# A change to a kernel

A Trainium2 kernel in Tile for eight cores. Each change is traced through the code before it is run; then its result is given, and at the end why.

## The inputs

From the reference program:

~~~python
kernel_name = 'mk_macaron_d1_jaxref_r8_fa618f'
_drawn_inputs = setup_float32
def setup_float32(seed: int=0):
    np.random.seed(seed)
    _w = jnp.asarray
    def _L0_attn_setup():
        import jax, jax.numpy as jnp
        import numpy as np
        EMBED_DIM = 128
        NUM_HEADS = 16
        HEAD_DIM = EMBED_DIM // NUM_HEADS
        KERNEL_SIZE = 64
        B, L = (2, 256)
        key = jax.random.key(0)
        ks = jax.random.split(key, 6)
        x = jax.random.normal(ks[0], (B, L, EMBED_DIM), dtype=jnp.float32)
        qkv_w = jax.random.normal(ks[1], (EMBED_DIM, 3 * EMBED_DIM), dtype=jnp.float32) / np.sqrt(EMBED_DIM)
        qkv_b = jnp.zeros((3 * EMBED_DIM,), dtype=jnp.float32)
        out_w = jax.random.normal(ks[2], (EMBED_DIM, EMBED_DIM), dtype=jnp.float32) / np.sqrt(EMBED_DIM)
        out_b = jnp.zeros((EMBED_DIM,), dtype=jnp.float32)
        proj = jax.random.normal(ks[3], (NUM_HEADS, HEAD_DIM, KERNEL_SIZE), dtype=jnp.float32) / np.sqrt(HEAD_DIM)
        return {'x': x, 'qkv_w': qkv_w, 'qkv_b': qkv_b, 'out_w': out_w, 'out_b': out_b, 'proj': proj}
    _L0_attn_in = _L0_attn_setup()
    def _L0_ffn_setup():
        import jax, jax.numpy as jnp
        import numpy as np
        B, S, D, F, E = (8, 128, 128, 512, 8)
        EPS = 1e-05
        key = jax.random.key(0)
        ks = jax.random.split(key, 4)
        s = 0.02
        return {'input_features': jax.random.normal(ks[0], (B, S, D), jnp.float32), 'centroids': jax.random.normal(ks[1], (E, D), jnp.float32) * 0.1, 'ln_g': jnp.ones((E, D), jnp.float32), 'ln_b': jnp.zeros((E, D), jnp.float32), 'w1': jax.random.normal(ks[2], (E, D, F), jnp.float32) * s, 'b1': jnp.zeros((E, F), jnp.float32), 'w2': jax.random.normal(ks[3], (E, F, D), jnp.float32) * s, 'b2': jnp.zeros((E, D), jnp.float32)}
    _L0_ffn_in = _L0_ffn_setup()
    _d = {'L0_attn_x': _L0_attn_in['x'], 'L0_attn_qkv_w': _L0_attn_in['qkv_w'], 'L0_attn_qkv_b': _L0_attn_in['qkv_b'], 'L0_attn_out_w': _L0_attn_in['out_w'], 'L0_attn_out_b': _L0_attn_in['out_b'], 'L0_attn_proj': _L0_attn_in['proj'], 'L0_ffn_centroids': _L0_ffn_in['centroids'], 'L0_ffn_ln_g': _L0_ffn_in['ln_g'], 'L0_ffn_ln_b': _L0_ffn_in['ln_b'], 'L0_ffn_w1': _L0_ffn_in['w1'], 'L0_ffn_b1': _L0_ffn_in['b1'], 'L0_ffn_w2': _L0_ffn_in['w2'], 'L0_ffn_b2': _L0_ffn_in['b2']}
    _x0 = _d['L0_attn_x']
    _d['L0_attn_x'] = jax.random.normal(jax.random.fold_in(jax.random.key(0), 1), (2, 1024, 128), dtype=_x0.dtype)
    del _x0
    return _d
def setup_float32(seed=0):
    import zlib
    import numpy as np
    out = dict(_drawn_inputs(seed))
    spreads = {'L0_attn_qkv_b': (0.0, 0.1),
     'L0_attn_out_b': (0.0, 0.1),
     'L0_ffn_ln_g': (1.0, 0.6),
     'L0_ffn_ln_b': (0.0, 2.0),
     'L0_ffn_b1': (0.0, 0.558),
     'L0_ffn_b2': (0.0, 0.1)}
    factors = {}
    for name, (base, spread) in spreads.items():
        noise = np.random.default_rng([zlib.crc32(name.encode()), seed]).standard_normal(out[name].shape)
        drawn = base * np.exp(spread * noise) if base else spread * noise
        out[name] = jnp.asarray(drawn.astype(out[name].dtype))
    for name, factor in factors.items():
        out[name] = (out[name] * factor).astype(out[name].dtype)
    return out
def setup_inputs():
    return {k: jnp.asarray(v).astype(jnp.bfloat16) for k, v in setup_float32(0).items()}
~~~

## The kernel

This version passes the check below. Lines that stand in the diff are not repeated here, as marked.

~~~python
from concourse import mybir
import concourse.bass as bass
BF = mybir.dt.bfloat16
# ... lines 4 to 9 stand in the diff
    return {"L0_attn_x": (("core_a"), ("core_b", "hbm"), None)}
def kernel(tc, ins, outs):
    nc = tc.nc
    v, act, pe, pool, sp = nc.vector, nc.scalar, nc.tensor, nc.gpsimd, nc.sync
    out = outs[0]
    X = ins["L0_attn_x"]
    with (
        tc.sbuf_pool(name="c", bufs=1) as cp,
        tc.sbuf_pool(name="w", bufs=1) as wp,
        tc.sbuf_pool(name="h", bufs=4) as hp,
        tc.sbuf_pool(name="s", bufs=2) as wk,
# ... lines 21 to 35 stand in the diff
        w2 = wp.tile([128, 8, 4, 128], BF, name="w2")
        qkvw = wp.tile([128, 384], BF, name="qkvw")
        def ldw(lo, hi):
# ... lines 39 to 46 stand in the diff
        act.preload_act_table_set("natural_log_exp_and_others")
        wz = cp.tile([128, 128], BF, name="wz")
        v.memset(wz[:], 0.0)
        ident = cp.tile([128, 128], BF, name="ident")
# ... lines 51 to 153 stand in the diff
                        pe.matmul(ps[:], h[:, c, t * 128:(t + 1) * 128], w2[:, e, c, :], start=(c == 0), stop=(c == 3))
                    if e == 7:
# ... lines 156 to 259 stand in the diff
            b = (j // 4) * 4
            if j > b:
                pool.memset(tbl[:, j, b:j], 1.0)
        wsel = cp.tile([128, 8], F32, name="wsel")
# ... lines 264 to 276 stand in the diff
        pool.tensor_tensor(cb[:], smT[:, 8:16], smT[:, 0:8], A.subtract)
        pool.tensor_scalar(cb[:], cb[:], 1.0 / 128, None, A.mult)
# ... lines 279 to 286 stand in the diff
        rr = wk.tile([128, 2], F32, name="arr")
        nb = wk.tile([128, 2], F32, name="anb")
        zb = wk.tile([128, 2, 128], BF, name="azb")
        for t in range(2):
            v.bn_stats(st[:, t, :], x2[:, t, :])
            v.bn_aggr(mv[:, t, :], st[:, t, :])
# ... lines 293 to 300 stand in the diff
            pe.transpose(pz[:, t, :], zb[:, t, :], ident[:])
        act.copy(zT[:].rearrange("p k t -> p t k"), pz[:])
# ... lines 303 to 324 stand in the diff
        for t in range(2):
            for p in range(8):
                rhs = va[:, t, 2 * p:2 * p + 2, :].rearrange("p h d -> p (h d)")
                pe.matmul(psS[:, 18 * p:18 * p + 18], kf[:, t, 128 * p:128 * p + 128], rhs,
                          start=False, stop=(t == 1), skip_group_check=True)
        for p in range(8):
            rhs = va[:, 0, 2 * p:2 * p + 2, :].rearrange("p h d -> p (h d)")
            pe.matmul(ps0[:, 18 * p:18 * p + 18], kf[:, 0, 128 * p:128 * p + 128], rhs, start=True, stop=True)
        send = wp.tile([128, 144], BF, name="send")
        every = wp.tile([128, 8, 144], BF, name="every")
        bm = bmask[:].rearrange("p a b c -> p (a b c)")
        v.tensor_tensor(send[:], psS[:], bm, A.mult)
        s0 = wp.tile([128, 144], BF, name="s0")
        with tc.collective(replica_groups=[list(range(8))], shared_outs=[every[:]], sems=1) as cc:
            (rsem,) = cc.sems
# ... lines 340 to 396 stand in the diff
            pj = pa.tile([128, 128], F32, name="pj", tag="acc")
# ... lines 398 to 414 stand in the diff
            inc = cc.remote_dma_broadcast_einops(alls[:].rearrange("p r t f -> p r (t f)"), x4[:].rearrange("p t f -> p (t f)"),
                                                 remote_sem=rsem, repeat="R p f -> S p R f")
            cc.wait_inc(rsem, inc, acquire=[alls[:]])
        o = out[:, :, :].flatten().rearrange("(r p f) -> p r f", r=8, p=128)
        af = alls[:].rearrange("p r t f -> p r (t f)")
        sp.dma_start(out=o[:, 0:4], in_=af[:, 0:4])
        act.dma_start(out=o[:, 4:8], in_=af[:, 4:8])
~~~

## The check

Each version is built for the chip and then run in the instruction-level simulator with its race detector on. The run must end, and the outputs must be finite and agree with the reference within bounds. A version can fail by a data race, a semaphore race, a deadlock, NaN or inf, wrong values, a read of memory that it has not written, or a refusal by the build. The simulator fills memory that was never written with NaN and refuses most reads of bytes that still belong to an earlier tile. Tile gives a tile its slot at its first write; tiles of one tag take their slots in the order in which the code first writes them, while other ready work may be reordered; a deadlock over slots is found when the kernel is built.

## Change 1, to the kernel above

~~~diff
--- before.py
+++ after.py
@@ -4,6 +4,7 @@
 F32 = mybir.dt.float32
 A = mybir.AluOpType
 AF = mybir.ActivationFunctionType
+ET = mybir.EngineType
 EPS = 1e-5
 BIG = 3.0e38
 def input_shard_spec():
@@ -21,15 +22,20 @@
         tc.psum_pool(name="big", bufs=4) as pb,
         tc.psum_pool(name="acc", bufs=2) as pa,
         tc.psum_pool(name="tp", bufs=2) as pt,
+        tc.manual_schedule(engines={ET.PE, ET.DVE, ET.Activation}),
     ):
         def big():
             return pb.tile([128, 512], F32, name="big", tag="big")
+        def warm(n, rhs, lhs=None):
+            ps = big()
+            for _ in range(n):
+                pe.matmul(ps[:, 0:128], wz[:], rhs, start=True, stop=True)
         x0 = wp.tile([128, 2, 128], BF, name="x0")
         sp.dma_start(out=x0[:].rearrange("p t f -> p (t f)"), in_=X[:, :, :].flatten().rearrange("(p f) -> p f", p=128))
         sm = wp.tile([24, 128], BF, name="sm")
         act.dma_start(out=sm[0:8, :], in_=ins["L0_ffn_ln_g"][:, :])
+        act.dma_start(out=sm[16:24, :], in_=ins["L0_ffn_centroids"][:, :])
         sp.dma_start(out=sm[8:16, :], in_=ins["L0_ffn_ln_b"][:, :])
-        act.dma_start(out=sm[16:24, :], in_=ins["L0_ffn_centroids"][:, :])
         b1r = wp.tile([8, 512], BF, name="b1r")
         sp.dma_start(out=b1r[:], in_=ins["L0_ffn_b1"][:, :])
         w1 = wp.tile([128, 8, 512], BF, name="w1")
@@ -39,8 +45,8 @@
             sp.dma_start(out=w1[:, lo:hi, :], in_=ins["L0_ffn_w1"][lo:hi, :, :].rearrange("e d f -> d e f"))
             sp.dma_start(out=w2[:, lo:hi, :, :], in_=ins["L0_ffn_w2"][lo:hi, :, :].rearrange("e (p c) d -> p e c d", c=4))
         ldw(0, 1)
+        ldw(1, 2)
         sp.dma_start(out=qkvw[:], in_=ins["L0_attn_qkv_w"][:, :])
-        ldw(1, 2)
         ldw(2, 4)
         ldw(4, 6)
         ldw(6, 8)
@@ -51,103 +57,133 @@
         v.memset(ident[:], 0.0)
         pool.affine_select(out=ident[:], in_=ident[:], compare_op=A.not_equal, fill=1.0, base=0,
                            pattern=[[-1, 128]], channel_multiplier=1)
+        one1 = cp.tile([128, 1], F32, name="one1")
+        v.memset(one1[:], 1.0)
+        hm = cp.tile([128, 4, 4], BF, name="hm")
+        v.memset(hm[:], 1.0)
         inv128 = cp.tile([1, 128], BF, name="inv128")
         v.memset(inv128[:], 1.0 / 128)
         ones = cp.tile([1, 128], BF, name="ones")
         v.memset(ones[:], 1.0)
-        zrow = cp.tile([1, 288], BF, name="zrow")
+        zrow = cp.tile([1, 144], BF, name="zrow")
         v.memset(zrow[:], 0.0)
-        one1 = cp.tile([128, 1], F32, name="one1")
-        v.memset(one1[:], 1.0)
-        cen = cp.tile([128, 128], BF, name="cen")
-        v.tensor_scalar(cen[:], ident[:], 1.0, -1.0 / 128, A.mult, A.add)
-        hm = cp.tile([128, 16], BF, name="hm")
-        v.memset(hm[:], 1.0)
-        pool.affine_select(out=hm[:], in_=hm[:], compare_op=A.is_ge, fill=0.0, base=0,
-                           pattern=[[-8, 16]], channel_multiplier=1)
-        pool.affine_select(out=hm[:], in_=hm[:], compare_op=A.is_ge, fill=0.0, base=7,
-                           pattern=[[8, 16]], channel_multiplier=-1)
         proj = wp.tile([128, 64], BF, name="proj")
         pool.dma_start(out=proj[:], in_=ins["L0_attn_proj"][:, :, :].rearrange("h d m -> (h d) m"))
         qkvb = wp.tile([128, 2], BF, name="qkvb")
         pool.dma_start(out=qkvb[:], in_=ins["L0_attn_qkv_b"][0:256].rearrange("(t p) -> p t", p=128))
         b2 = wp.tile([8, 128], BF, name="b2")
         pool.dma_start(out=b2[:], in_=ins["L0_ffn_b2"][:, :])
-        def warm(n, rhs):
-            pw0 = pb.tile([128, 512], F32, name="big", tag="big")
-            for _ in range(n):
-                pe.matmul(pw0[:, 0:128], wz[:], rhs, start=True, stop=True)
-        warm(38, wz[:])
+        pool.affine_select(out=hm[:], in_=hm[:], compare_op=A.is_ge, fill=0.0, base=0,
+                           pattern=[[-32, 4], [-8, 4]], channel_multiplier=1)
+        pool.affine_select(out=hm[:], in_=hm[:], compare_op=A.is_ge, fill=0.0, base=7,
+                           pattern=[[32, 4], [8, 4]], channel_multiplier=-1)
         smT = wp.tile([128, 24], F32, name="smT")
         smC = wp.tile([128, 8], BF, name="smC")
         Ch = wp.tile([128, 8], BF, name="Ch")
         Cl = wp.tile([128, 8], BF, name="Cl")
         b1f = wp.tile([128, 4, 8], F32, name="b1f")
         W1s = wp.tile([128, 8, 4, 128], BF, name="W1s")
-        def ffn(x, xo, folded):
-            st = wk.tile([128, 2, 6], F32, name="st")
-            mv = wk.tile([128, 2, 2], F32, name="mv")
-            vv = wk.tile([128, 2, 2], F32, name="vv")
-            rr = wk.tile([128, 2, 2], F32, name="rr")
-            nb = wk.tile([128, 2], F32, name="nb")
-            zb = wk.tile([128, 2, 128], BF, name="zb")
-            for t in range(2):
-                v.bn_stats(st[:, t, :], x[:, t, :])
-                v.bn_aggr(mv[:, t, :], st[:, t, :])
-            v.tensor_scalar(vv[:, 0, :], mv[:, :, 1], 1.0 + EPS, EPS * EPS, A.mult, A.add)
-            v.tensor_scalar(vv[:, 1, :], mv[:, :, 1], EPS, None, A.add)
-            vf, rf = vv[:].rearrange("p a b -> p (a b)"), rr[:].rearrange("p a b -> p (a b)")
-            act.activation(rf, vf, AF.Ln)
-            act.activation(rf, rf, AF.Exp, scale=-0.5)
-            pz = pt.tile([128, 2, 128], BF, name="pz", tag="tp")
-            for t in range(2):
-                if folded:
-                    v.scalar_tensor_tensor(nb[:, t:t + 1], mv[:, t, 0:1], rr[:, 0, t:t + 1], one1[:], A.mult, A.subtract)
-                    v.tensor_scalar(zb[:, t, :], x[:, t, :], rr[:, 0, t:t + 1], nb[:, t:t + 1], A.mult, A.subtract)
-                else:
-                    v.tensor_scalar(zb[:, t, :], x[:, t, :], mv[:, t, 0:1], rr[:, 0, t:t + 1], A.subtract, A.mult)
-                pe.transpose(pz[:, t, :], zb[:, t, :], ident[:])
-            zT = wk.tile([128, 256], BF, name="zT")
-            pzf = pz[:].rearrange("p t k -> p (t k)")
-            if folded:
-                act.copy(zT[:], pzf)
-                xe = [zT] * 8
-            else:
-                xe = [wk.tile([128, 256], BF, name=f"xe{e}", tag=f"xe{e}") for e in range(8)]
-                act.activation(xe[0][:], pzf, AF.Identity, scale=smT[:, 0:1], bias=smT[:, 8:9])
-                v.tensor_copy(zT[:], pzf)
-                v.tensor_scalar(xe[1][:], zT[:], smT[:, 1:2], smT[:, 9:10], A.mult, A.add)
-                for e in range(2, 8):
-                    pool.tensor_scalar(xe[e][:], zT[:], smT[:, e:e + 1], smT[:, 8 + e:9 + e], A.mult, A.add)
-            paff = pt.tile([128, 2, 8], F32, name="paff", tag="tp")
-            for t in range(2):
-                pe.matmul(paff[:, t, :], zT[:, 128 * t:128 * t + 128], Ch[:], start=True, stop=False)
-                pe.matmul(paff[:, t, :], zT[:, 128 * t:128 * t + 128], Cl[:], start=False, stop=True)
-            mx = wk.tile([128, 2, 8], F32, name="mx")
-            sc = wk.tile([128, 2, 8], F32, name="sc")
-            scb = wk.tile([128, 2, 8], BF, name="scb")
-            al = wk.tile([128, 2], F32, name="al")
-            ha = wk.tile([128, 2], F32, name="ha")
-            nr = wk.tile([128, 2], F32, name="nr")
-            hr = wk.tile([128, 2], F32, name="hr")
-            hb = wk.tile([128, 2], F32, name="hb")
-            base = wk.tile([128, 2, 128], F32, name="base")
-            v.scalar_tensor_tensor(nr[:], vv[:, 0, :], -1.0, rr[:, 0, :], A.mult, A.mult)
-            v.tensor_tensor(nr[:], nr[:], rr[:, 1, :], A.mult)
-            v.tensor_scalar(hr[:], rr[:, 1, :], 0.5, 1.0, A.mult, A.add)
-            v.scalar_tensor_tensor(hb[:], mv[:, :, 0], 0.5, rr[:, 1, :], A.mult, A.mult)
-            for t in range(2):
-                v.max(mx[:, t, :], paff[:, t, :])
-            for t in range(2):
-                act.activation(al[:, t:t + 1], mx[:, t, 0:1], AF.Exp, scale=nr[:, t:t + 1])
-            v.tensor_scalar(ha[:], al[:], 2.0, 2.0, A.mult, A.add)
-            v.reciprocal(ha[:], ha[:])
-            for t in range(2):
-                v.tensor_scalar(sc[:, t, :], paff[:, t, :], mx[:, t, 0:1], ha[:, t:t + 1], A.is_equal, A.mult)
-            for t in range(2):
-                v.tensor_scalar(base[:, t, :], x[:, t, :], hr[:, t:t + 1], hb[:, t:t + 1], A.mult, A.subtract)
-            cur = [base[:, t, :] for t in range(2)]
-            def down(e, h):
+        cen = cp.tile([128, 128], BF, name="cen")
+        class Ffn:
+            def stats(s, x):
+                s.x = x
+                s.st = wk.tile([128, 2, 6], F32, name="st")
+                s.mv = wk.tile([128, 2, 2], F32, name="mv")
+                s.vv = wk.tile([128, 2, 2], F32, name="vv")
+                s.rr = wk.tile([128, 2, 2], F32, name="rr")
+                for t in range(2):
+                    v.bn_stats(s.st[:, t, :], x[:, t, :])
+                for t in range(2):
+                    v.bn_aggr(s.mv[:, t, :], s.st[:, t, :])
+                v.tensor_scalar(s.vv[:, 0, :], s.mv[:, :, 1], 1.0 + EPS, EPS * EPS, A.mult, A.add)
+                v.tensor_scalar(s.vv[:, 1, :], s.mv[:, :, 1], EPS, None, A.add)
+                vf, rf = s.vv[:].rearrange("p a b -> p (a b)"), s.rr[:].rearrange("p a b -> p (a b)")
+                act.activation(rf, vf, AF.Ln)
+                act.activation(rf, rf, AF.Exp, scale=-0.5)
+            def norm(s, folded):
+                x, mv, rr = s.x, s.mv, s.rr
+                nb = wk.tile([128, 2], F32, name="nb")
+                zb = wk.tile([128, 2, 128], BF, name="zb")
+                s.pz = pt.tile([128, 2, 128], BF, name="pz", tag="tp")
+                for t in range(2):
+                    if folded:
+                        v.scalar_tensor_tensor(nb[:, t:t + 1], mv[:, t, 0:1], rr[:, 0, t:t + 1], one1[:], A.mult, A.subtract)
+                        v.tensor_scalar(zb[:, t, :], x[:, t, :], rr[:, 0, t:t + 1], nb[:, t:t + 1], A.mult, A.subtract)
+                    else:
+                        v.tensor_scalar(zb[:, t, :], x[:, t, :], mv[:, t, 0:1], rr[:, 0, t:t + 1], A.subtract, A.mult)
+                    pe.transpose(s.pz[:, t, :], zb[:, t, :], ident[:])
+                s.pzf = s.pz[:].rearrange("p t k -> p (t k)")
+                s.zT = wk.tile([128, 256], BF, name="zT")
+            def route_mm(s):
+                s.paff = pt.tile([128, 2, 8], F32, name="paff", tag="tp")
+                for t in range(2):
+                    pe.matmul(s.paff[:, t, :], s.zT[:, 128 * t:128 * t + 128], Ch[:], start=True, stop=False)
+                    pe.matmul(s.paff[:, t, :], s.zT[:, 128 * t:128 * t + 128], Cl[:], start=False, stop=True)
+            def route_pre(s):
+                s.nr = wk.tile([128, 2], F32, name="nr")
+                hr = wk.tile([128, 2], F32, name="hr")
+                hb = wk.tile([128, 2], F32, name="hb")
+                s.base = wk.tile([128, 2, 128], F32, name="base")
+                v.scalar_tensor_tensor(s.nr[:], s.vv[:, 0, :], -1.0, s.rr[:, 0, :], A.mult, A.mult)
+                v.tensor_tensor(s.nr[:], s.nr[:], s.rr[:, 1, :], A.mult)
+                v.tensor_scalar(hr[:], s.rr[:, 1, :], 0.5, 1.0, A.mult, A.add)
+                v.scalar_tensor_tensor(hb[:], s.mv[:, :, 0], 0.5, s.rr[:, 1, :], A.mult, A.mult)
+                for t in range(2):
+                    pool.tensor_scalar(s.base[:, t, :], s.x[:, t, :], hr[:, t:t + 1], hb[:, t:t + 1], A.mult, A.subtract)
+                s.cur = [s.base[:, t, :] for t in range(2)]
+            def route_max(s):
+                s.mx = wk.tile([128, 2, 8], F32, name="mx")
+                s.al = wk.tile([128, 2], F32, name="al")
+                for t in range(2):
+                    v.max(s.mx[:, t, :], s.paff[:, t, :])
+                for t in range(2):
+                    act.activation(s.al[:, t:t + 1], s.mx[:, t, 0:1], AF.Exp, scale=s.nr[:, t:t + 1])
+            def route_sel(s):
+                s.sc = wk.tile([128, 2, 8], F32, name="sc")
+                ha = wk.tile([128, 2], F32, name="ha")
+                v.tensor_scalar(ha[:], s.al[:], 2.0, 2.0, A.mult, A.add)
+                v.reciprocal(ha[:], ha[:])
+                for t in range(2):
+                    v.tensor_scalar(s.sc[:, t, :], s.paff[:, t, :], s.mx[:, t, 0:1], ha[:, t:t + 1], A.is_equal, A.mult)
+                s.scb = wk.tile([128, 2, 8], BF, name="scb")
+                v.tensor_copy(s.scb[:], s.sc[:])
+            def bias_a(s):
+                s.poh = pt.tile([8, 2, 128], BF, name="poh", tag="tp")
+                for t in range(2):
+                    pe.transpose(s.poh[:, t, :], s.scb[:, t, :], ident[:])
+                s.ohT = wk.tile([8, 2, 128], BF, name="ohT")
+                v.tensor_copy(s.ohT[:], s.poh[:])
+            def bias_b(s):
+                pb2 = pt.tile([128, 2, 128], F32, name="pb2", tag="tp")
+                for t in range(2):
+                    pe.matmul(pb2[:, t, :], s.ohT[:, t, :], b2[:], start=True, stop=True)
+                for t in range(2):
+                    o = wk.tile([128, 128], F32, name="run", tag=f"run{t}")[:]
+                    v.tensor_tensor(o, pb2[:, t, :], s.cur[t], A.add)
+                    s.cur[t] = o
+            def up(s, e, folded, rhs, dve):
+                h = hp.tile([128, 4, 256], BF, name="h")
+                for k in range(2):
+                    ps = big()
+                    for cc in range(2):
+                        c = 2 * k + cc
+                        wl = W1s[:, e, c, :] if folded else w1[:, e, :].rearrange("p (j c) -> p c j", c=4)[:, c, :]
+                        pe.matmul(ps[:, cc * 256:(cc + 1) * 256], wl, rhs, start=True, stop=True)
+                    if folded:
+                        o = h[:, 2 * k:2 * k + 2, :].rearrange("p c k -> p (c k)")
+                        if 2 * k in dve:
+                            v.tensor_scalar(o, ps[:], 0.0, None, A.max)
+                        else:
+                            act.activation(o, ps[:], AF.Relu)
+                        continue
+                    for cc in range(2):
+                        c = 2 * k + cc
+                        if c in dve:
+                            v.tensor_scalar(h[:, c, :], ps[:, cc * 256:(cc + 1) * 256], b1f[:, c, e:e + 1], 0.0, A.add, A.max)
+                        else:
+                            act.activation(h[:, c, :], ps[:, cc * 256:(cc + 1) * 256], AF.Relu, bias=b1f[:, c, e:e + 1])
+                return h
+            def down(s, e, h, xo):
                 for t in range(2):
                     ps = pa.tile([128, 128], F32, name="acc", tag="acc")
                     for c in range(4):
@@ -156,104 +192,86 @@
                         o = xo[:, t, :]
                     else:
                         o = wk.tile([128, 128], F32, name="run", tag=f"run{t}")[:]
-                    v.scalar_tensor_tensor(o, ps[:], sc[:, t, e:e + 1], cur[t], A.mult, A.add)
-                    cur[t] = o
-            prev = None
-            for e in range(8):
-                h = hp.tile([128, 4, 256], BF, name="h")
-                for k in range(2):
-                    ps = big()
-                    for cc in range(2):
-                        c = 2 * k + cc
-                        wl = W1s[:, e, c, :] if folded else w1[:, e, :].rearrange("p (j c) -> p c j", c=4)[:, c, :]
-                        pe.matmul(ps[:, cc * 256:(cc + 1) * 256], wl, xe[e][:], start=True, stop=True)
-                    if folded:
-                        o = h[:, 2 * k:2 * k + 2, :].rearrange("p c k -> p (c k)")
-                        if k == 0 or e in (0, 3, 6):
-                            act.activation(o, ps[:], AF.Relu)
-                        else:
-                            v.tensor_scalar(o, ps[:], 0.0, None, A.max)
-                        continue
-                    for cc in range(2):
-                        c = 2 * k + cc
-                        if c < 3:
-                            act.activation(h[:, c, :], ps[:, cc * 256:(cc + 1) * 256], AF.Relu, bias=b1f[:, c, e:e + 1])
-                        else:
-                            v.tensor_scalar(h[:, c, :], ps[:, cc * 256:(cc + 1) * 256], b1f[:, c, e:e + 1], 0.0, A.add, A.max)
-                if prev is not None:
-                    down(e - 1, prev)
-                prev = h
-                if e == 3:
-                    v.tensor_copy(scb[:], sc[:])
-                    poh = pt.tile([8, 2, 128], BF, name="poh", tag="tp")
-                    for t in range(2):
-                        pe.transpose(poh[:, t, :], scb[:, t, :], ident[:])
-                    ohT = wk.tile([8, 2, 128], BF, name="ohT")
-                    v.tensor_copy(ohT[:], poh[:])
-                    pb2 = pt.tile([128, 2, 128], F32, name="pb2", tag="tp")
-                    for t in range(2):
-                        pe.matmul(pb2[:, t, :], ohT[:, t, :], b2[:], start=True, stop=True)
-                    for t in range(2):
-                        o = wk.tile([128, 128], F32, name="run", tag=f"run{t}")[:]
-                        v.tensor_tensor(o, pb2[:, t, :], cur[t], A.add)
-                        cur[t] = o
-            down(7, prev)
-            warm(24, prev[:, 3, 0:128])
+                    v.scalar_tensor_tensor(o, ps[:], s.sc[:, t, e:e + 1], s.cur[t], A.mult, A.add)
+                    s.cur[t] = o
+        warm(24, wz[:])
+        f1 = Ffn()
+        f1.stats(x0)
         psm = pt.tile([128, 24], BF, name="psm", tag="tp")
         pe.transpose(psm[:], sm[:], ident[0:24, 0:24])
+        v.tensor_scalar(cen[:], ident[:], 1.0, -1.0 / 128, A.mult, A.add)
         v.tensor_copy(smT[:], psm[:])
         v.tensor_copy(smC[:], psm[:, 16:24])
         pcc = pt.tile([128, 8], F32, name="pcc", tag="tp")
         pe.matmul(pcc[:], cen[:], smC[:], start=True, stop=True)
-        v.tensor_copy(Ch[:], pcc[:])
-        v.tensor_tensor(Cl[:], pcc[:], Ch[:], A.subtract)
         pb1 = pt.tile([128, 4, 8], BF, name="pb1", tag="tp")
         for c in range(4):
             pe.transpose(pb1[:, c, :], b1r[:].rearrange("e (j c) -> e c j", c=4)[:, c, :], ident[0:8, 0:8])
         v.tensor_copy(b1f[:], pb1[:])
-        pw = pt.tile([128, 2, 128], BF, name="pw", tag="tp")
-        for k in range(2):
-            pe.transpose(pw[:, k, :], qkvw[:, k * 128:(k + 1) * 128], ident[:])
-        qb32 = wp.tile([128, 2], F32, name="qb32")
-        v.tensor_scalar(qb32[:], qkvb[:], 1.0 / 128, None, A.mult)
-        ssum = wp.tile([128, 2], F32, name="ssum")
-        v.tensor_reduce(ssum[:], pw[:], mybir.AxisListType.X, A.add)
-        v.scalar_tensor_tensor(qb32[:], ssum[:], -1.0 / 128, qb32[:], A.mult, A.add)
-        wT = wp.tile([128, 2, 128], BF, name="wT")
-        for k in range(2):
-            v.tensor_scalar(wT[:, k, :], pw[:, k, :], qb32[:, k:k + 1], None, A.add)
-        bd = wp.tile([128, 16, 64], BF, name="bd")
-        pool.tensor_tensor(bd[:], proj[:].unsqueeze(1).to_broadcast([128, 16, 64]),
-                           hm[:].unsqueeze(2).to_broadcast([128, 16, 64]), A.mult)
-        wqk = wp.tile([128, 2, 1024], BF, name="wqk")
-        for k in range(2):
-            for j in range(2):
-                ps = big()
-                pe.matmul(ps[:], wT[:, k, :], bd[:, 8 * j:8 * j + 8, :].rearrange("p h m -> p (h m)"), start=True, stop=True)
-                if j == 0:
-                    act.copy(wqk[:, k, 512 * j:512 * j + 512], ps[:])
-                else:
-                    v.tensor_copy(wqk[:, k, 512 * j:512 * j + 512], ps[:])
+        v.tensor_copy(Ch[:], pcc[:])
+        v.tensor_tensor(Cl[:], pcc[:], Ch[:], A.subtract)
+        f1.norm(False)
+        xe = [wk.tile([128, 256], BF, name=f"xe{e}", tag=f"xe{e}") for e in range(8)]
+        act.activation(xe[0][:], f1.pzf, AF.Identity, scale=smT[:, 0:1], bias=smT[:, 8:9])
+        v.tensor_copy(f1.zT[:], f1.pzf)
+        for e in range(2, 8):
+            pool.tensor_scalar(xe[e][:], f1.zT[:], smT[:, e:e + 1], smT[:, 8 + e:9 + e], A.mult, A.add)
+        v.tensor_scalar(xe[1][:], f1.zT[:], smT[:, 1:2], smT[:, 9:10], A.mult, A.add)
+        f1.route_pre()
         x2 = wp.tile([128, 2, 128], F32, name="x2")
-        ffn(x0, x2, False)
+        hh = {}
+        hh[0] = f1.up(0, False, xe[0][:], (3,))
+        f1.route_mm()
+        f1.route_max()
+        f1.route_sel()
+        for e in range(1, 8):
+            hh[e] = f1.up(e, False, xe[e][:], (2, 3) if e in (3, 6) else (3,))
+            f1.down(e - 1, hh[e - 1], x2)
+            if e == 2:
+                pw = pt.tile([128, 2, 128], BF, name="pw", tag="tp")
+                for k in range(2):
+                    pe.transpose(pw[:, k, :], qkvw[:, k * 128:(k + 1) * 128], ident[:])
+                qb32 = wp.tile([128, 2], F32, name="qb32")
+                hm4 = wp.tile([128, 4], F32, name="hm4")
+                ssum = wp.tile([128, 2], F32, name="ssum")
+                v.tensor_reduce(ssum[:], pw[:], mybir.AxisListType.X, A.add)
+                v.tensor_scalar(qb32[:], qkvb[:], 1.0 / 128, None, A.mult)
+                v.scalar_tensor_tensor(qb32[:], ssum[:], -1.0 / 128, qb32[:], A.mult, A.add)
+                v.tensor_reduce(hm4[:], hm[:].rearrange("p g j -> p j g"), mybir.AxisListType.X, A.add)
+            if e == 3:
+                wT = wp.tile([128, 2, 128], BF, name="wT")
+                for k in range(2):
+                    v.tensor_scalar(wT[:, k, :], pw[:, k, :], qb32[:, k:k + 1], None, A.add)
+                bd = wp.tile([128, 4, 64], BF, name="bd")
+                pool.tensor_tensor(bd[:], proj[:].unsqueeze(1).to_broadcast([128, 4, 64]),
+                                   hm4[:].unsqueeze(2).to_broadcast([128, 4, 64]), A.mult)
+            if e == 4:
+                f1.bias_a()
+            if e == 5:
+                f1.bias_b()
+        f1.down(7, hh[7], x2)
+        tri = cp.tile([128, 128], BF, name="tri")
+        pool.memset(tri[:], 1.0)
+        pool.affine_select(out=tri[:], in_=tri[:], compare_op=A.is_ge, fill=0.0, base=0,
+                           pattern=[[1, 128]], channel_multiplier=-1)
         neg = cp.tile([128, 4, 128], BF, name="neg")
         pool.memset(neg[:], 0.0)
         pool.affine_select(out=neg[:], in_=neg[:], compare_op=A.is_ge, fill=-BIG, base=0,
                            pattern=[[0, 4], [1, 128]], channel_multiplier=-1)
-        tri = cp.tile([128, 128], BF, name="tri")
-        pool.memset(tri[:], 1.0)
-        pool.affine_select(out=tri[:], in_=tri[:], compare_op=A.is_ge, fill=0.0, base=0,
-                           pattern=[[1, 128]], channel_multiplier=-1)
+        bmask = cp.tile([128, 8, 2, 9], BF, name="bmask")
+        pool.memset(bmask[:], 0.0)
+        pool.memset(bmask[0:64, :, 0, :], 1.0)
+        pool.memset(bmask[64:128, :, 1, :], 1.0)
+        va = cp.tile([128, 2, 16, 9], BF, name="va")
+        pool.memset(va[:], 1.0)
         vbr = wp.tile([1, 128], BF, name="vbr")
         pool.dma_start(out=vbr[:], in_=ins["L0_attn_qkv_b"][256:384].rearrange("(o p) -> o p", o=1))
         outw = wp.tile([128, 128], BF, name="outw")
         pool.dma_start(out=outw[:], in_=ins["L0_attn_out_w"][:, :])
         obr = wp.tile([1, 128], BF, name="obr")
         pool.dma_start(out=obr[:], in_=ins["L0_attn_out_b"][:].rearrange("(o p) -> o p", o=1))
-        bmask = cp.tile([128, 8, 2, 9], BF, name="bmask")
-        pool.memset(bmask[:], 0.0)
-        pool.memset(bmask[0:64, :, 0, :], 1.0)
-        pool.memset(bmask[64:128, :, 1, :], 1.0)
+        b1l = wp.tile([1, 4096], BF, name="b1l")
+        pool.dma_start(out=b1l[:], in_=ins["L0_ffn_b1"][:, :].rearrange("(o e) f -> o (e f)", o=1))
         tbl = cp.tile([128, 8, 8], F32, name="tbl")
         pool.memset(tbl[:], 0.0)
         for j in range(8):
@@ -264,13 +282,6 @@
         pid = pool.partition_id()
         pool.tensor_copy(wsel[:], tbl[:].rearrange("p a b -> p (a b)")[:, bass.ds(pid * 8, 8)])
         wI = cp.tile([128, 8, 128], BF, name="wI")
-        va = cp.tile([128, 2, 16, 9], BF, name="va")
-        pool.memset(va[:], 1.0)
-        wv = wp.tile([128, 128], BF, name="wv")
-        pv = pt.tile([128, 128], F32, name="pv", tag="tp")
-        pe.matmul(pv[:], cen[:], qkvw[:, 256:384], start=True, stop=False)
-        pe.matmul(pv[:], inv128[:], vbr[:], start=False, stop=True)
-        act.copy(wv[:], pv[:])
         pool.tensor_tensor(wI[:], ident[:].unsqueeze(1).to_broadcast([128, 8, 128]),
                            wsel[:].unsqueeze(2).to_broadcast([128, 8, 128]), A.mult)
         cb = wp.tile([128, 8], F32, name="cb")
@@ -279,8 +290,22 @@
         Me = wp.tile([128, 8, 128], BF, name="Me")
         for e in range(8):
             pool.tensor_scalar(Me[:, e, :], ident[:], smT[:, e:e + 1], cb[:, e:e + 1], A.mult, A.add)
-        b1l = wp.tile([1, 4096], BF, name="b1l")
-        pool.dma_start(out=b1l[:], in_=ins["L0_ffn_b1"][:, :].rearrange("(o e) f -> o (e f)", o=1))
+        wqk = wp.tile([128, 2, 1024], BF, name="wqk")
+        wqk_ps = []
+        for g in range(4):
+            ps = big()
+            wqk_ps.append(ps)
+            for k in range(2):
+                pe.matmul(ps[:, 256 * k:256 * k + 256], wT[32 * g:32 * g + 32, k, :],
+                          bd[32 * g:32 * g + 32, :, :].rearrange("p h m -> p (h m)"), start=True, stop=True)
+        pv = pt.tile([128, 128], F32, name="pv", tag="tp")
+        pe.matmul(pv[:], cen[:], qkvw[:, 256:384], start=True, stop=False)
+        pe.matmul(pv[:], inv128[:], vbr[:], start=False, stop=True)
+        wv = wp.tile([128, 128], BF, name="wv")
+        def wqk_evac(g):
+            act.copy(wqk[:, :, 256 * g:256 * g + 256], wqk_ps[g][:].rearrange("p (k m) -> p k m", k=2))
+        wqk_evac(0)
+        wqk_evac(1)
         st = wk.tile([128, 2, 6], F32, name="ast")
         mv = wk.tile([128, 2, 2], F32, name="amv")
         vv = wk.tile([128, 2], F32, name="avv")
@@ -293,8 +318,12 @@
         v.tensor_scalar(vv[:], mv[:, :, 1], EPS, None, A.add)
         act.activation(rr[:], vv[:], AF.Ln)
         act.activation(rr[:], rr[:], AF.Exp, scale=-0.5)
+        wqk_evac(2)
+        wqk_evac(3)
+        act.copy(wv[:], pv[:])
         pz = pt.tile([128, 2, 128], BF, name="pz", tag="tp")
         zT = wk.tile([128, 128, 2], BF, name="azT")
+        warm(12, hh[7][:, 3, 0:128])
         for t in range(2):
             v.scalar_tensor_tensor(nb[:, t:t + 1], mv[:, t, 0:1], rr[:, t:t + 1], one1[:], A.mult, A.subtract)
             v.tensor_scalar(zb[:, t, :], x2[:, t, :], rr[:, t:t + 1], nb[:, t:t + 1], A.mult, A.subtract)
@@ -303,22 +332,28 @@
         zTf = zT[:].rearrange("p k t -> p (k t)")
         pvv = pt.tile([128, 2, 128], F32, name="pvv", tag="tp")
         kf = wp.tile([128, 2, 1024], BF, name="kf")
-        n = 0
-        def relu(o, i):
-            nonlocal n
-            if n % 2 == 0:
+        def relu(on_act, o, i):
+            if on_act:
                 act.activation(o, i, AF.Relu)
             else:
                 v.tensor_scalar(o, i, 0.0, None, A.max)
-            n += 1
         for t in range(2):
             pe.matmul(pvv[:, t, :], zTf[:, 128 * t:128 * t + 128], wv[:], start=True, stop=True)
+        v.tensor_copy(va[:, :, :, 0:8], pvv[:].rearrange("p t (h d) -> p t h d", d=8))
         for t in range(2):
             for j in range(2):
                 ps = big()
                 pe.matmul(ps[:], zTf[:, 128 * t:128 * t + 128], wqk[:, 1, 512 * j:512 * j + 512], start=True, stop=True)
-                relu(kf[:, t, 512 * j:512 * j + 512], ps[:])
-        v.tensor_copy(va[:, :, :, 0:8], pvv[:].rearrange("p t (h d) -> p t h d", d=8))
+                relu(j == 0, kf[:, t, 512 * j:512 * j + 512], ps[:])
+        fT = [wp.tile([128, 8, 256], BF, name="qT"), wp.tile([128, 8, 256], BF, name="kT")]
+        def qk(g):
+            for k in range(2):
+                ps = big()
+                for cc2 in range(2):
+                    p = 2 * g + cc2
+                    pe.matmul(ps[:, cc2 * 256:cc2 * 256 + 256], wqk[:, k, p * 128:p * 128 + 128], zTf, start=True, stop=True)
+                relu(k == 0, fT[k][:, 2 * g:2 * g + 2, :].rearrange("p a b -> p (a b)"), ps[:])
+        qk(0)
         psS = pt.tile([128, 144], F32, name="psS", tag="tp")
         ps0 = pt.tile([128, 144], F32, name="ps0", tag="tp")
         pe.matmul(psS[:], zrow[:, 0:128], zrow[:, 0:144], start=True, stop=False, skip_group_check=True)
@@ -340,57 +375,78 @@
             inc = cc.remote_dma_broadcast_einops(every[:], send[:], remote_sem=rsem, repeat="R p f -> S p R f")
             cc.wait_inc(rsem, inc, acquire=[every[:]])
         v.tensor_tensor(s0[:], ps0[:], bm, A.mult)
-        fT = [wp.tile([128, 8, 256], BF, name="qT"), wp.tile([128, 8, 256], BF, name="kT")]
-        for g in range(4):
-            for k in range(2):
-                ps = big()
-                for cc2 in range(2):
-                    p = 2 * g + cc2
-                    pe.matmul(ps[:, cc2 * 256:cc2 * 256 + 256], wqk[:, k, p * 128:p * 128 + 128], zTf, start=True, stop=True)
-                relu(fT[k][:, 2 * g:2 * g + 2, :].rearrange("p a b -> p (a b)"), ps[:])
-        po = pa.tile([128, 2, 16, 9], F32, name="po", tag="acc")
-        pe.matmul(po[:].rearrange("p a b c -> p (a b c)"), zrow[:, 0:128], zrow[:, 0:288], start=True, stop=False, skip_group_check=True)
-        for g in range(2):
-            for t in range(2):
-                for hh in range(2):
-                    ps = big()
-                    on_act = hh == 0
-                    if on_act:
-                        pe.matmul(ps[:], ident[:], neg[:].rearrange("p a b -> p (a b)"), start=True, stop=False, skip_group_check=True)
-                    sl = slice(64 * hh, 64 * hh + 64)
-                    for k in range(4):
-                        p = 4 * g + k
-                        pe.matmul(ps[:, 128 * k:128 * k + 128], fT[1][sl, p, 128 * t:128 * t + 128],
-                                  fT[0][sl, p, 128 * t:128 * t + 128], start=not on_act, stop=True, skip_group_check=True)
-                    P = hp.tile([128, 4, 128], BF, name="P")
-                    if on_act:
-                        act.activation(P[:].rearrange("p a b -> p (a b)"), ps[:], AF.Relu)
-                    else:
-                        v.tensor_tensor(P[:], ps[:].rearrange("p (a b) -> p a b", a=4),
-                                        tri[:].unsqueeze(1).to_broadcast([128, 4, 128]), A.mult)
-                    for k in range(4):
-                        h = 2 * (4 * g + k) + hh
-                        pe.matmul(po[:, t, h, :], P[:, k, :], va[:, t, h, :], start=False, stop=False, skip_group_check=True)
-        pp = pt.tile([128, 144], F32, name="pp", tag="tp")
-        for r in range(8):
-            pe.matmul(pp[:], wI[:, r, :], every[:, r, :], start=(r == 0), stop=(r == 7))
-        sp0 = wp.tile([128, 144], BF, name="sp0")
-        sp1 = wp.tile([128, 144], BF, name="sp1")
-        act.copy(sp0[:], pp[:])
-        v.tensor_tensor(sp1[:], pp[:], s0[:], A.add)
-        for t, s in ((0, sp0), (1, sp1)):
+        qk(1)
+        qk(2)
+        qk(3)
+        po = [pa.tile([128, 16, 9], F32, name="po", tag="acc") for _ in range(2)]
+        for t in range(2):
+            pe.matmul(po[t][:].rearrange("p b c -> p (b c)"), zrow[:, 0:128], zrow[:, 0:144], start=True, stop=False, skip_group_check=True)
+        def scores(t, g, hh_):
+            ps = big()
+            on_act = hh_ == 0
+            if on_act:
+                pe.matmul(ps[:], ident[:], neg[:].rearrange("p a b -> p (a b)"), start=True, stop=False, skip_group_check=True)
+            sl = slice(64 * hh_, 64 * hh_ + 64)
+            for k in range(4):
+                p = 4 * g + k
+                pe.matmul(ps[:, 128 * k:128 * k + 128], fT[1][sl, p, 128 * t:128 * t + 128],
+                          fT[0][sl, p, 128 * t:128 * t + 128], start=not on_act, stop=True, skip_group_check=True)
+            P = hp.tile([128, 4, 128], BF, name="P")
+            if on_act:
+                act.activation(P[:].rearrange("p a b -> p (a b)"), ps[:], AF.Relu)
+            else:
+                v.tensor_tensor(P[:], ps[:].rearrange("p (a b) -> p a b", a=4),
+                                tri[:].unsqueeze(1).to_broadcast([128, 4, 128]), A.mult)
+            return P
+        def apply(t, g, hh_, P):
+            for k in range(4):
+                h = 2 * (4 * g + k) + hh_
+                pe.matmul(po[t][:, h, :], P[:, k, :], va[:, t, h, :], start=False, stop=False, skip_group_check=True)
+        sps = [wp.tile([128, 144], BF, name="sp0"), wp.tile([128, 144], BF, name="sp1")]
+        def inter(t):
             for p in range(8):
-                pe.matmul(po[:, t, 2 * p:2 * p + 2, :].rearrange("p h d -> p (h d)"), fT[0][:, p, 128 * t:128 * t + 128],
-                          s[:, 18 * p:18 * p + 18], start=False, stop=True, skip_group_check=True)
+                pe.matmul(po[t][:, 2 * p:2 * p + 2, :].rearrange("p h d -> p (h d)"), fT[0][:, p, 128 * t:128 * t + 128],
+                          sps[t][:, 18 * p:18 * p + 18], start=False, stop=True, skip_group_check=True)
         rec = wk.tile([128, 2, 16], F32, name="rec")
         ctx = wk.tile([128, 2, 16, 8], BF, name="ctx")
-        v.tensor_scalar(rec[:], po[:, :, :, 8], 1e-6, None, A.add)
-        v.reciprocal(rec[:], rec[:])
+        def normalise(t):
+            v.tensor_scalar(rec[:, t, :], po[t][:, :, 8], 1e-6, None, A.add)
+            v.reciprocal(rec[:, t, :], rec[:, t, :])
+            v.tensor_tensor(ctx[:, t, :, :], po[t][:, :, 0:8], rec[:, t, :].unsqueeze(2).to_broadcast([128, 16, 8]), A.mult)
+        units = [(t, g, hh_) for t in range(2) for g in range(2) for hh_ in range(2)]
+        Ps = {}
+        for i, u in enumerate(units):
+            Ps[u] = scores(*u)
+            if i >= 2:
+                apply(*units[i - 2], Ps[units[i - 2]])
+            if i == 6:
+                pp = pt.tile([128, 144], F32, name="pp", tag="tp")
+                for r in range(8):
+                    pe.matmul(pp[:], wI[:, r, :], every[:, r, :], start=(r == 0), stop=(r == 7))
+                act.copy(sps[0][:], pp[:])
+                v.tensor_tensor(sps[1][:], pp[:], s0[:], A.add)
         pc = pt.tile([128, 2, 128], BF, name="pc", tag="tp")
-        for t in range(2):
-            v.tensor_tensor(ctx[:, t, :, :], po[:, t, :, 0:8], rec[:, t, :].unsqueeze(2).to_broadcast([128, 16, 8]), A.mult)
+        inter(0)
+        normalise(0)
+        apply(*units[6], Ps[units[6]])
+        apply(*units[7], Ps[units[7]])
+        inter(1)
+        normalise(1)
+        fold_ps = {}
+        def fold_mm(e):
+            ps = big()
+            fold_ps[e] = ps
+            pe.matmul(ps[:], Me[:, e, :], w1[:, e, :], start=True, stop=False)
+            pe.matmul(ps[:], inv128[:], b1l[:, e * 512:(e + 1) * 512], start=False, stop=True)
+        def fold_evac(e):
+            act.copy(W1s[:, e, :, :], fold_ps[e][:].rearrange("p (j c) -> p c j", c=4))
+        for e in range(2):
+            fold_mm(e)
+        for t in range(2):
             pe.transpose(pc[:, t, :], ctx[:, t, :, :].rearrange("p h d -> p (h d)"), ident[:])
         cT = wk.tile([128, 128, 2], BF, name="cT")
+        fold_evac(0)
+        fold_evac(1)
         act.copy(cT[:].rearrange("p k t -> p (k t)"), pc[:].rearrange("p t k -> p (t k)"))
         x3 = wp.tile([128, 2, 128], F32, name="x3")
         for t in range(2):
@@ -398,17 +454,36 @@
             pe.matmul(pj[:], ones[:], obr[:], start=True, stop=False)
             pe.matmul(pj[:], cT[:, :, t], outw[:], start=False, stop=True)
             v.tensor_tensor(x3[:, t, :], pj[:], x2[:, t, :], A.add)
-        for e in range(8):
-            ps = big()
-            pe.matmul(ps[:], Me[:, e, :], w1[:, e, :], start=True, stop=False)
-            pe.matmul(ps[:], inv128[:], b1l[:, e * 512:(e + 1) * 512], start=False, stop=True)
-            src = ps[:].rearrange("p (j c) -> p c j", c=4)
-            if e % 2 == 0:
-                act.copy(W1s[:, e, :, :], src)
-            else:
-                v.tensor_copy(W1s[:, e, :, :], src)
+        for e in range(2, 6):
+            fold_mm(e)
+        for e in range(2, 4):
+            fold_evac(e)
+        f2 = Ffn()
+        f2.stats(x3)
+        for e in range(4, 6):
+            fold_evac(e)
+        f2.norm(True)
+        act.copy(f2.zT[:], f2.pzf)
+        f2.route_mm()
+        f2.route_pre()
+        f2.route_max()
         x4 = wp.tile([128, 2, 128], BF, name="x4")
-        ffn(x3, x4, True)
+        zT2 = f2.zT[:]
+        g = {}
+        g[0] = f2.up(0, True, zT2, ())
+        f2.route_sel()
+        fold_mm(6)
+        fold_mm(7)
+        fold_evac(6)
+        fold_evac(7)
+        for e in range(1, 8):
+            g[e] = f2.up(e, True, zT2, (2,) if e in (1, 3, 4, 5, 6, 7) else ())
+            f2.down(e - 1, g[e - 1], x4)
+            if e == 3:
+                f2.bias_a()
+            if e == 5:
+                f2.bias_b()
+        f2.down(7, g[7], x4)
         alls = wp.tile([128, 8, 2, 128], BF, name="alls")
         with tc.collective(replica_groups=[list(range(8))], shared_outs=[alls[:]], sems=1) as cc:
             (rsem,) = cc.sems
~~~

### Trace

1. The diff, in order.
- The header adds `ET` and `tc.manual_schedule` for PE, DVE and Activation, and `big()`-based `warm`.
- Loads: the centroid DMA and `ldw(1, 2)` move.
- Constants: `hm` becomes [128,4,4], `zrow` shrinks to 144, and `cen` moves.
- `ffn` becomes class `Ffn`, with `base` moved to the Pool engine and the bias step split.
- Setup and FFN 1 are interleaved. `bd` shrinks to [128,4,64], and `hm4` is new.
- `wqk` is built by four K=32 row groups.
- `kf`, `va` and `qk` are reordered. `po` splits into two `acc` tiles, scores are applied two units late, and the fold is spread out.

2. Does the manual order leave a name unwritten? `cen` is allocated before the class and written by `v.tensor_scalar(cen[:], ident[:], ...)` before `pe.matmul(pcc[:], cen[:], smC[:], ...)`. `one1` and `hm` have memsets early, and `proj` keeps its DMA. `b1l` is loaded before the fold. `vbr` is loaded before `pv`. Each reader follows its writer in trace order, so an edge exists.

3. `hm` by hand. The first select keeps p - 32g - 8j >= 0, and the second keeps 7 - p + 32g + 8j >= 0. So hm[p,g,j] is 1 exactly when p//8 = 4g + j. For p = 0 it is (0,0); for p = 77 it is head 9, (2,1); for p = 127 it is (3,3). `hm4` sums over g, leaving a 1 at j = (p//8) % 4. The shapes are [128,4,4] reduced to [128,4], and the output is F32.

4. `wqk`. `wT[32 * g:32 * g + 32, k, :]` is [32,128] and the `bd` slice is [32,256]. For g = 0 the output columns are heads 0 to 3; for g = 2, heads 8 to 11; for g = 3, heads 12 to 15. `wqk_evac(g)` puts columns 256k to 256k+255 into `wqk[:, k, 256g:256g+256]`. This equals the old product, since the other partitions contributed zeros. Are starts 0, 32, 64 and 96 legal? The Trainium skill's TensorE page gives exactly these tile rows.

5. Do different row tiles share a bank? The PSUM page says two TensorE writes from different row tiles into one bank collide. Each g has its own `big()` tile of 128 x 512 F32, one full bank, and both k writes in it come from the same row tile. The second k start clears only bits; the first half is complete, so its data stays. The four banks are distinct. `warm(12, ...)` then needs a fifth slot and gets the one freed by `wqk_evac(0)`, which stands earlier on Activation and does not depend on `warm`. Closed.

6. Slots of `tp`, two banks. `psm`, `pcc`, then `pb1`: `pb1` needs `psm` free, and its readers `smT` and `smC` precede anything on DVE that waits for `pb1`. Then `b1f`, `Ch` and `Cl` free both. `pz` and `paff` take them. `pw` at e = 2 follows the `pz` readers; `paff` was released by `route_sel`. `poh` at e = 4 and `pb2` at e = 5 come after `wT` has read `pw` at e = 3. Later come `pv` and the attention `pz`; `pvv` needs `pv` free, and `act.copy(wv[:], pv[:])` precedes the `zT` copy. `psS` and `ps0` need `pz` and `pvv`, freed by the `zT` copy and the `va` copy, both earlier. `pp` and `pc` follow `send` and `s0`. No wait points backwards.

7. Slots of `acc`. `down` takes two per expert, each freed by its DVE add. The two `po` tiles are held until `normalise(0)` and `normalise(1)`; the only new `acc` tile after them is `pj`, later in PE order. The first `pj` needs `po[0]`, read last by `normalise(0)`.

8. Slots of `big` in the fold. `fold_mm(0)` and `(1)` precede `fold_evac(0)` and `(1)`, with the `pc` transposes between on PE. Then experts 2 to 5 fill four slots; `fold_evac(2)` and `(3)` come before `f2.stats`, and `(4)` and `(5)` before `f2.norm`. Nothing on PE between these needs a fifth. `up(0)` takes two, `fold_mm(6)` and `(7)` two more. Activation first does the `al` Exp, which waits for `paff` through DVE; `route_mm` precedes `up(0)` on PE. Closed. `W1s[:, 6]` and `W1s[:, 7]` are written before `up(6)` and `up(7)`.

9. FFN loop by hand. `up(0)` uses `dve=(3,)`: channels 0 to 2 on Activation, 3 on DVE. At e = 1, `down(0)` reads `cur`, the Pool-written `base`. At e = 5 `bias_b` rewrites `cur` after `down(4)`. `down(7)` writes `x2`. Each `run` tag holds two slots: the new tile and the current one. `hh[7]` is read by `warm` before its `h` slot is wanted again, since `g[0]` to `g[2]` take older slots and a later claimant waits for that read. The Pool `base` reads `x`, `hr` and `hb` from SBUF only, which that engine can reach.

10. Folded branch: `if 2 * k in dve` with `(2,)` puts k = 1 on DVE, and with `()` both on Activation. Every column of `h` is written either way.

11. Score pipeline. Units 0 to 3 have t = 0. At i = 2 unit 0 is applied; at i = 5 unit 3; at i = 7 unit 5; then 6 and 7 explicitly. Could `P`, with four slots, block? Unit 4 needs unit 0 applied, which is earlier in PE order. `inter(0)` follows all t = 0 applies and precedes only t = 1 ones, which write another bank. `po[t]` starts with `zrow[:, 0:144]`, 16 x 9 = 144 columns, and only this write has `start=True`.

12. Could `pp` hang on the collective? At i = 6 PE reads `every`, whose sending needs `send`, which is earlier on DVE and depends on `kf` and `va`, all earlier. Each core sends before it needs the others. `s0` precedes `sps[1]` on DVE. The semaphore lines in the two collectives are unchanged, and no new increment joins `rsem`.

13. Shadowing: `g = {}` is a kernel variable, but `qk`, `scores` and `apply` take `g` as an argument; `hh_` keeps the dictionary `hh` intact. `rec` is written per t before its broadcast read, and `ctx` halves are disjoint.

14. ACT and DVE both read `pp`, and both read one `big` bank for k = 1 in FFN 1. These are tracked per bank, so the accesses are ordered.

15. No fault follows from the printed lines. The riskiest new access is the K=32 row-group product into `big`, closed by `ps = big()` inside `for g in range(4)`, which gives each row tile its own bank. Next is the fixed engine order over four `big` slots, closed by the placement of each `fold_evac`. The forecast is that the version passes; the remaining doubt is a builder rule on partition start 96 or on the manual schedule.

Verdict before the run: it passes the check (chance of passing: 80 in 100).

### Result

The version passed the check.

## Why change 1 passed

A near version deadlocked:

~~~text
concourse.bass_interp.DeadlockException: Deadlock detected!
Tile pz_223 (needed by I-225, InstMatmult from kernel.py::114) is waiting for a slot of tag 'tp' of pool 'tp' (bufs=2); all of that tag's slots are held by pb1_216, pcc_214.
If the tiles on a line above must be live at the same time, raise bufs= for their tag or give some of them another tag.
Core 0, ins I-227, InstMatmult from kernel.py::114 deadlocked waiting for instruction I-225, InstMatmult from kernel.py::114 to start in instruction I-227
Core 0, ins I-237, InstActivation from kernel.py::212 deadlocked waiting for instruction I-225, InstMatmult from kernel.py::114 to complete in instruction I-237
[cut]
~~~

From that version to this one:

~~~diff
--- before.py
+++ after.py
@@ -208,4 +208,7 @@
         for c in range(4):
             pe.transpose(pb1[:, c, :], b1r[:].rearrange("e (j c) -> e c j", c=4)[:, c, :], ident[0:8, 0:8])
+        v.tensor_copy(b1f[:], pb1[:])
+        v.tensor_copy(Ch[:], pcc[:])
+        v.tensor_tensor(Cl[:], pcc[:], Ch[:], A.subtract)
         f1.norm(False)
         xe = [wk.tile([128, 256], BF, name=f"xe{e}", tag=f"xe{e}") for e in range(8)]
@@ -214,7 +217,4 @@
         for e in range(2, 8):
             pool.tensor_scalar(xe[e][:], f1.zT[:], smT[:, e:e + 1], smT[:, 8 + e:9 + e], A.mult, A.add)
-        v.tensor_copy(b1f[:], pb1[:])
-        v.tensor_copy(Ch[:], pcc[:])
-        v.tensor_tensor(Cl[:], pcc[:], Ch[:], A.subtract)
         v.tensor_scalar(xe[1][:], f1.zT[:], smT[:, 1:2], smT[:, 9:10], A.mult, A.add)
         f1.route_pre()
~~~

The tightest place is tag `tp` with two slots under a fixed engine order. `psm`, `pcc` and `pb1` are followed by `pz`, first written by the transposes in `f1.norm(False)`. `pz` needs one of the slots held by `pcc` and `pb1` to be given back, and these go only after their last readers: `v.tensor_copy(b1f[:], pb1[:])` for `pb1`, and `v.tensor_copy(Ch[:], pcc[:])` with the `Cl` subtract for `pcc`. In the passing version all three stand before `f1.norm(False)`, so VectorE frees both slots without depending on `pz`.

In the near version they stood after `v.tensor_copy(f1.zT[:], f1.pzf)`, which reads `pz`. `tc.manual_schedule` names DVE, so the printed order holds: VectorE waits at the `zT` copy for the transposes, the transposes wait for a slot, and the slot waits for copies queued behind the `zT` copy. The message names this: "Tile pz_223 ... is waiting for a slot of tag 'tp'", with "pb1_216, pcc_214" as holders. The Activation entry, I-237, only waits for the same transposes; it is likely the `xe[0]` activation.

The rule comes from the message and the code: under a fixed order, when all of a tag's slots are held, the last readers of at least one of the slot holders must not stand behind an instruction that needs the tile waiting for a slot.

The trace in hindsight. The forecast was right. Step 6 decided it: "Then `b1f`, `Ch` and `Cl` free both. `pz` and `paff` take them." It walked the slots correctly, though it did not say that VectorE would block at the `zT` copy had the three lines stood later.

Step 9 holds at "since `g[0]` to `g[2]` take older slots". Tag `h` has four slots and eight tiles in FFN 1, so `hh[4]` to `hh[7]` hold them; `g[0]` to `g[2]` take those of `hh[4]` to `hh[6]`, and `g[3]` takes that of `hh[7]`, after `warm` has read it.

Step 7 is false at "the only new `acc` tile after them is `pj`": `pj` is allocated twice, and each `f2.down` then takes two more `acc` tiles. Its conclusion stands, since all of these come later in PE order and each is freed by its own VectorE add.

The pass settles step 15's doubt about partition start 96 and the manual schedule for build and simulator only; a chip run is not run.

To carry over. When engines are put under a manual order, check for each tile of a full tag that the last readers of at least one of the slot holders stand, on their engine, before any instruction that needs the new tile.
